# A change to a kernel

A Trainium2 kernel in Tile for eight cores. Each change is traced through the code before it is run; then its result is given, and at the end why.

## The inputs

From the reference program:

~~~python
kernel_name = 'mk_metaformer_d1_conv_nchw512_r2_ff7dfa'
~~~

The reference program's inputs, by name, type and shape, before any split over the cores:

~~~text
x: bfloat16 [4, 256, 32, 32]
L0_conv_gn_gamma: bfloat16 [256]
L0_conv_gn_beta: bfloat16 [256]
L0_conv_qkv_w: bfloat16 [768, 256, 16]
L0_conv_qkv_b: bfloat16 [768]
L0_conv_proj_w: bfloat16 [256, 256, 5]
L0_conv_proj_b: bfloat16 [256]
~~~

## The kernel

This version passes the check below. Parts that the changes do not touch are left out, as marked.

~~~python
from contextlib import ExitStack
from itertools import chain
import concourse.bass as bass
import concourse.tile as tile
from concourse import mybir
from concourse.libnrt import PhysicalAddress, logical_to_physical_core_id, get_dma_mask_from_physical
BF = mybir.dt.bfloat16
F32 = mybir.dt.float32
I32 = mybir.dt.int32
ALU = mybir.AluOpType
ACTF = mybir.ActivationFunctionType
AX = mybir.AxisListType
POOL = mybir.EngineType.Pool
PEE = mybir.EngineType.PE
ACTE = mybir.EngineType.Activation
DVEE = mybir.EngineType.DVE
SAFE = 262144.0
L = 260
NV = 258
def input_shard_spec():
    return {
        "x": ("core_a", None, None, None),
        "L0_conv_qkv_w": (("core_b", "hbm"), None, None),
        "L0_conv_qkv_b": (("core_b", "hbm"),),
    }
def _phys(arm, rank):
    base = arm.logical - arm.logical % 8
    return logical_to_physical_core_id(base + rank, arm.node_id_4, trn_type="TRN2")
def _pick(mask, taken, n):
    got = [e for e in range(16) if (mask >> e) & 1 and not (taken >> e) & 1][:n]
    assert len(got) == n
    return sum(1 << e for e in got)
def kernel(tc, ins, outs):
# ... lines 34 to 42 left out
    V, S, P, T, Y = nc.vector, nc.scalar, nc.gpsimd, nc.tensor, nc.sync
# ... lines 44 to 50 left out
    ):
        S.preload_act_table_set("natural_log_exp_and_others")
        x_sb = []
        for b in range(2):
            xt = cp.tile([128, 2, 1024], BF, name=f"x{b}")
            x_sb.append(xt)
        def load_x(b):
            for ct in range(2):
                Y.dma_start(out=x_sb[b][:, ct, :], in_=xf[b, ct * 128:(ct + 1) * 128, :])
        load_x(0)
        wn = wp.tile([128, 256, 16], BF, name="wn")
        for ch in range(2):
            Y.dma_start(out=wn[:, ch * 128:(ch + 1) * 128, :], in_=qkv_w[0:128, ch * 128:(ch + 1) * 128, :])
        gb = cp.tile([128, 2, 2], BF, name="gb")
        Y.dma_start(out=gb[:, 0, :], in_=gam[:].rearrange("(t p) -> p t", p=128))
        Y.dma_start(out=gb[:, 1, :], in_=bet[:].rearrange("(t p) -> p t", p=128))
        wvn = wp.tile([128, 128, 16], BF, name="wvn")
# ... lines 68 to 70 left out
        qb16 = cp.tile([128, 2], BF, name="qb16")
# ... lines 72 to 74 left out
        pn = wp.tile([128, 2, 256, 5], BF, name="pn")
        for ot in range(2):
            Y.dma_start(out=pn[:, ot], in_=pw_d[ot * 128:(ot + 1) * 128, :, :])
        pb16 = cp.tile([1, 256], BF, name="pb16")
# ... lines 79 to 81 left out
        xq = cp.tile([128, 2, 2, 2, 128], BF, name="xq")
# ... lines 83 to 86 left out
        ones = cp.tile([128, 1], BF, name="ones")
        P.memset(ones[:], 1.0)
        gind = cp.tile([128, 16], BF, name="gind")
# ... lines 90 to 94 left out
        eps_t = cp.tile([128, 2], F32, name="eps_t")
        P.memset(eps_t[:, 0:1], 1e-5)
        P.memset(eps_t[:, 1:2], 1e-6)
        ident = cp.tile([128, 128], BF, name="ident")
# ... lines 99 to 101 left out
        eights = cp.tile([128, 32], BF, name="eights")
        P.memset(eights[:], 8.0)
        co_t = []
        for b in range(2):
            c = cp.tile([128, 8, 6], BF, name=f"co{b}")
            P.memset(c[:, :, 4], 0.0)
            co_t.append(c)
        exp_g = cp.tile([32, 256], F32, name="exp_g")
# ... lines 110 to 114 left out
        Z, QK, KZ, VT, HB = [], [], [], [], []
        for b in range(2):
            z = cp.tile([128, 4, 2, L], BF, name=f"z{b}")
# ... lines 118 to 120 left out
        gbf = cp.tile([128, 2, 2], F32, name="gbf")
        qbf = cp.tile([128, 2], F32, name="qbf")
        iab = cp.tile([128, 2, 64], BF, name="iab")
        code = cp.tile([128, 3, 16], F32, name="code")
        mask = cp.tile([128, 3], I32, name="mask")
        code2 = cp.tile([128, 2, 24], I32, name="code2")
        pb8 = cp.tile([1, 256], BF, name="pb8")
        lsel = cp.tile([128, 128], BF, name="lsel")
        for b in range(2):
            qk = cp.tile([128, 1024], BF, name=f"qk{b}")
            kz = cp.tile([128, 1024], BF, name=f"kz{b}")
            QK.append(qk)
            KZ.append(kz)
            vt = cp.tile([128, 8, 65], BF, name=f"vt{b}")
            VT.append(vt)
            HB.append([cp.tile([64, 516], BF, name=f"hb{b}{hf}") for hf in range(2)])
        hx = [[sp.tile([128, 2, 132], BF, name=f"hx{b}{hf}") for hf in range(2)] for b in range(2)]
        gath = sp.tile([128, 2, 2, 2, 8, 128], BF, name="gath")
        glate = sp.tile([24, 8, 128], BF, name="glate")
# ... lines 140 to 151 left out
        ci = cp.tile([128, 5, 16], I32, name="ci")
# ... lines 153 to 165 left out
        def clear():
            P.tensor_copy(out=qbf[:], in_=qb16[:])
            P.tensor_scalar(out=pb8[:], in0=pb16[:], scalar1=0.125, scalar2=None, op0=ALU.mult)
            P.memset(lsel[:], 0.0)
            P.memset(gath[:].rearrange("p b c t r f -> p (b c t r f)").bitcast(I32), 0)
            P.memset(glate[:].rearrange("p r f -> p (r f)").bitcast(I32), 0)
        wqk = wp.tile([128, 2, 9, 4, 128], BF, name="wqk")
        wv = wp.tile([128, 2, 9, 2, 128], BF, name="wv")
        pT = wp.tile([128, 2, 5, 256], BF, name="pT")
        def wq_tr(ct, b1):
            ps = pp.tile([128, 8, 128], BF, name="wtr", tag="cv", bufs=4)
            for b0 in range(2):
                for j in range(4):
                    k = 4 * j + 2 * b1 + b0
                    T.transpose(ps[:, b0 * 4 + j, :], wn[:, ct * 128:(ct + 1) * 128, k], ident[:])
            return ps
        def wq_ev(ct, b1, ps, eng):
            dst = wqk[:, ct, 6 * b1:6 * b1 + 3:2].rearrange("p i j o -> p i (j o)")
            sv = ps[:].rearrange("p (i j) o -> p i (j o)", i=2)
            if eng is S:
                S.copy(out=dst, in_=sv)
            else:
                V.tensor_copy(out=dst, in_=sv)
        def wq_comb(ct):
            w = wqk[:, ct].rearrange("p i j o -> p i (j o)")
            V.tensor_tensor(out=w[:, 1:8:6], in0=w[:, 0:7:6], in1=w[:, 2:9:6], op=ALU.add)
            V.tensor_tensor(out=w[:, 4], in0=w[:, 1], in1=w[:, 7], op=ALU.add)
        def wq_comb_p(ct, o, a, c, E=P):
            w = wqk[:, ct].rearrange("p i j o -> p i (j o)")
            E.tensor_tensor(out=w[:, o], in0=w[:, a], in1=w[:, c], op=ALU.add)
        def weights_v():
            for b1 in range(2):
                ps = pp.tile([128, 8, 128], BF, name="wvt", tag="s", bufs=2)
                for b0 in range(2):
                    for sl in range(4):
                        j = (sl // 2) + 2 * (sl % 2)
                        k = 4 * j + 2 * b1 + b0
                        T.transpose(ps[:, b0 * 4 + sl, :], wvn[:, :, k], ident[:])
                for b0 in range(2):
                    i = 6 * b1 + 2 * b0
                    dst = wv[:, :, i].rearrange("p t j (h o) -> p t (j h) o", h=2)
                    sv = ps[:, b0 * 4:b0 * 4 + 4].rearrange("p s (t o) -> p t s o", t=2)
                    S.copy(out=dst, in_=sv)
                yield
            for ct in range(2):
                w = wv[:, ct].rearrange("p i j o -> p i (j o)")
                V.tensor_tensor(out=w[:, 1:8:6], in0=w[:, 0:7:6], in1=w[:, 2:9:6], op=ALU.add)
                V.tensor_tensor(out=w[:, 3:6], in0=w[:, 0:3], in1=w[:, 6:9], op=ALU.add)
        def weights_p():
            for ct in range(2):
                for k0 in (0, 4):
                    ks = list(range(k0, min(k0 + 4, 5)))
                    ps = pp.tile([128, 8, 128], BF, name="wpt", tag="s", bufs=2)
                    for i, k in enumerate(ks):
                        for ot in range(2):
                            T.transpose(ps[:, i * 2 + ot, :], pn[:, ot, ct * 128:(ct + 1) * 128, k], ident[:])
                    n = len(ks)
                    S.copy(out=pT[:, ct, k0:k0 + n, :].rearrange("p k o -> p (k o)"),
                           in_=ps[:, 0:2 * n].rearrange("p a o -> p (a o)"))
                    yield
        class Norm:
            def __init__(self, b):
                self.b, self.xs, self.z = b, x_sb[b], Z[b]
                self.co = co_t[b]
                self.xsq = kp.tile([128, 2, 1024], BF, name="xsq", tag="xsq", bufs=2)
                self.me = kp.tile([128, 8], F32, name="me", tag="me")
                self.var = kp.tile([128, 8], F32, name="var", tag="var")
                self.r = kp.tile([128, 8], F32, name="r", tag="r")
                self.nmr = kp.tile([128, 8], F32, name="nmr", tag="nmr")
                self.gs = kp.tile([128, 8, 4, 16], BF, name="gs", tag="gs")
                self.gm = kp.tile([32, 2], F32, name="gm", tag="gm")
                self.gv = kp.tile([32, 1], F32, name="gv", tag="gv")
                self.ad = kp.tile([128, 2, 2], F32, name="ad", tag="ad")
            def sq(self, ct, E):
                i, o = self.xs[:, ct], self.xsq[:, ct]
                if E is S:
                    S.activation(out=o, in_=i, func=ACTF.Square)
                else:
                    E.tensor_tensor(out=o, in0=i, in1=i, op=ALU.mult)
            def pss_mm(self, q):
                if q == 0:
                    self.pss = pp.tile([128, 2, 8], F32, name="pss", tag="av", bufs=1)
                sr = (self.xs, self.xsq)[q]
                for j in range(8):
                    for ct in range(2):
                        T.matmul(self.pss[:, q, j:j + 1], lhsT=sr[:, ct, j * 128:(j + 1) * 128], rhs=ones[:],
                                 start=ct == 0, stop=ct == 1)
            def pst_mm(self, q):
                if q == 0:
                    self.pst = pp.tile([128, 8, 4, 16], F32, name="pst", tag="ptr", bufs=1)
                sr = (self.xs, self.xsq)[q]
                for j in range(8):
                    for ct in range(2):
                        T.matmul(self.pst[:, j, 2 * q + ct, :], lhsT=sr[:, ct, j * 128:(j + 1) * 128], rhs=gind[:],
                                 start=True, stop=True)
            def sums(self):
                sm = kp.tile([128, 2, 8], F32, name="sm", tag="sm", bufs=1)
                V.tensor_reduce(out=sm[:].rearrange("p q j -> p j q"),
                                in_=self.pst[:].rearrange("p j (q t) g -> p j q (t g)", q=2), axis=AX.X, op=ALU.add)
                self.pss = sm
            def stat(self):
                me, var = self.me, self.var
                V.tensor_scalar(out=me[:], in0=self.pss[:, 0], scalar1=1.0 / 256, scalar2=None, op0=ALU.mult)
                V.tensor_tensor(out=var[:], in0=me[:], in1=me[:], op=ALU.mult)
                ex = kp.tile([128, 8], F32, name="ex", tag="ex")
                V.tensor_scalar(out=ex[:], in0=self.pss[:, 1], scalar1=1.0 / 256, scalar2=1e-6, op0=ALU.mult,
                                op1=ALU.add)
                V.tensor_tensor(out=var[:], in0=ex[:], in1=var[:], op=ALU.subtract)
                S.activation(out=self.r[:], in_=var[:], func=ACTF.Ln)
                S.activation(out=self.r[:], in_=self.r[:], func=ACTF.Exp, scale=-0.5)
            def gs_ev(self):
                S.copy(out=self.gs[:], in_=self.pst[:])
            def co_a(self):
                V.tensor_copy(out=self.co[:, :, 0], in_=self.r[:])
                V.scalar_tensor_tensor(out=self.co[:, :, 2], in0=self.me[:], scalar=-1.0, in1=self.r[:],
                                       op0=ALU.mult, op1=ALU.mult)
            def co_b(self):
                co, r, nmr = self.co, self.r, self.nmr
                V.scalar_tensor_tensor(out=nmr[:], in0=self.me[:], scalar=-1.0, in1=r[:], op0=ALU.mult, op1=ALU.mult)
                V.tensor_tensor(out=co[:, :, 5], in0=r[:], in1=r[:], op=ALU.mult)
                V.tensor_tensor(out=co[:, :, 3], in0=nmr[:], in1=nmr[:], op=ALU.mult)
                V.scalar_tensor_tensor(out=co[:, :, 1], in0=nmr[:], scalar=2.0, in1=r[:], op0=ALU.mult, op1=ALU.mult)
            def prb_mm(self, hf, q):
                if hf == 0 and q == 0:
                    self.rb = kp.tile([128, 2, 1024], BF, name="rb", tag="rb", bufs=1)
                    self.u = kp.tile([128, 2, 1024], BF, name="u", tag="u", bufs=1)
                cv = hf == 1 and self.b == 0
                prb = pp.tile([128, 512], F32, name="prb", tag="cv" if cv else "s", bufs=4 if cv else 2)
                for jj in range(4):
                    j = hf * 4 + jj
                    T.matmul(prb[:, jj * 128:(jj + 1) * 128],
                             lhsT=self.co[:, j, 2 * q:2 * q + 1].to_broadcast([128, 128]),
                             rhs=ident[:], start=True, stop=True)
                return prb
            def rb_ev(self, hf, q, prb, E):
                o = self.rb[:, q, hf * 512:(hf + 1) * 512]
                if E is S:
                    S.copy(out=o, in_=prb[:])
                else:
                    V.tensor_copy(out=o, in_=prb[:])
            def pg_mm(self):
                self.pg = pp.tile([32, 2], F32, name="pg", tag="av", bufs=1)
                n = 0
                for j in range(8):
                    for lhsT, c in ((self.gs[:, j, 0:2, :].rearrange("p t g -> p (t g)"), 0), (eights[:], 2),
                                    (self.gs[:, j, 2:4, :].rearrange("p t g -> p (t g)"), 4)):
                        T.matmul(self.pg[:], lhsT=lhsT, rhs=self.co[:, j, c:c + 2], start=n == 0, stop=n == 23)
                        n += 1
            def uh(self, hf, q):
                sl = slice(hf * 512, hf * 512 + 512)
                V.tensor_tensor(out=self.u[:, :, sl], in0=(self.u if q else self.xs)[:, :, sl],
                                in1=self.rb[:, q, sl].unsqueeze(1).to_broadcast([128, 2, 512]),
                                op=ALU.add if q else ALU.mult)
            def gm_a(self):
                V.tensor_scalar(out=self.gm[:, 0:1], in0=self.pg[:, 0:1], scalar1=1.0 / 8192, scalar2=None, op0=ALU.mult)
                V.tensor_scalar(out=self.gm[:, 1:2], in0=self.pg[:, 1:2], scalar1=1.0 / 8192, scalar2=1e-5, op0=ALU.mult,
                                op1=ALU.add)
            def gm_b(self):
                V.tensor_tensor(out=self.gv[:], in0=self.gm[:, 0:1], in1=self.gm[:, 0:1], op=ALU.mult)
            def gm_c(self):
                V.tensor_tensor(out=self.gv[:], in0=self.gm[:, 1:2], in1=self.gv[:], op=ALU.subtract)
                S.activation(out=self.gv[:], in_=self.gv[:], func=ACTF.Ln)
                S.activation(out=self.gm[:, 1:2], in_=self.gv[:], func=ACTF.Exp, scale=-0.5)
            def pe_mm(self):
                self.pe = pp.tile([128, 2, 2], F32, name="pe", tag="av", bufs=1)
                for ct in range(2):
                    T.matmul(self.pe[:, ct, :], lhsT=exp_g[:, ct * 128:(ct + 1) * 128], rhs=self.gm[:],
                             start=True, stop=True)
            def ad_op(self):
                ad, pe = self.ad, self.pe
                V.tensor_tensor(out=ad[:, 0], in0=pe[:, :, 1], in1=gbf[:, 0], op=ALU.mult)
                V.tensor_tensor(out=ad[:, 1], in0=pe[:, :, 0], in1=ad[:, 0], op=ALU.mult)
                V.tensor_tensor(out=ad[:, 1], in0=gbf[:, 1], in1=ad[:, 1], op=ALU.subtract)
            def zz(self, ct, E, a, n):
                uv = self.u[:, ct].rearrange("p (n f) -> p f n", f=4)
                sc, bi = self.ad[:, 0, ct:ct + 1], self.ad[:, 1, ct:ct + 1]
                if E is S:
                    S.activation(out=self.z[:, a:a + n, ct, 2:258], in_=uv[:, 1 + a:1 + a + n], func=ACTF.Identity,
                                 scale=sc, bias=bi)
                elif a == 3:
                    E.tensor_scalar(out=self.z[:, 3, ct, 1:257], in0=uv[:, 0], scalar1=sc, scalar2=bi,
                                    op0=ALU.mult, op1=ALU.add)
                else:
                    E.tensor_scalar(out=self.z[:, a, ct, 2:258], in0=uv[:, 1 + a], scalar1=sc, scalar2=bi,
                                    op0=ALU.mult, op1=ALU.add)
        G = {}
        def pre(b):
            z = Z[b]
            g = kp.tile([128, 9, 2, L], BF, name="g", tag="g")
            f = kp.tile([128, 2, 2, L], BF, name="f", tag="f", bufs=1)
            G[b] = [g[:, i] if i != 4 else z[:, 3] for i in range(9)]
            def sub(o, a, c):
                V.tensor_tensor(out=o, in0=a, in1=c, op=ALU.subtract)
            def sh(a):
                return a[:, :, 1:L]
            def lo(a):
                return a[:, :, 0:L - 1]
            sub(g[:, 3], z[:, 2], z[:, 3])
            sub(f[:, 0], z[:, 0], z[:, 1])
            sub(g[:, 0], f[:, 0], g[:, 3])
            yield
            sub(lo(g[:, 6]), sh(f[:, 0]), lo(g[:, 3]))
            yield
            sub(g[:, 1], z[:, 1], z[:, 3])
            sub(lo(g[:, 7]), sh(z[:, 1]), lo(z[:, 3]))
            yield
            sub(lo(g[:, 5]), sh(z[:, 0]), lo(z[:, 3]))
            sub(f[:, 1], z[:, 2], z[:, 1])
            yield
            sub(lo(g[:, 2]), lo(f[:, 1]), lo(g[:, 5]))
            sub(lo(g[:, 8]), sh(f[:, 1]), lo(g[:, 5]))
            yield
        def conv_qk(b):
            O = {}
            for i0 in (0, 1, 2):
                m1 = pp.tile([128, 256], F32, name="m1", tag="cv", bufs=4)
                mA = pp.tile([128, 2, 256], F32, name="mA", tag="cv", bufs=4)
                order = ((0, mA[:, 0]), (2, mA[:, 1]), (1, m1[:]))
                if i0 != 0 or b == 1:
                    order = (order[2], order[0], order[1])
                s1 = kp.tile([128, 256], F32, name="s1", tag="s1", bufs=2)
                for n1, (i1, dst) in enumerate(order):
                    i = 3 * i1 + i0
                    n = 0
                    for ct in range(2):
                        for j in range(4):
                            T.matmul(dst, lhsT=wqk[:, ct, i, j, :], rhs=G[b][i][:, ct, j:j + 256],
                                     start=n == 0, stop=n == 7)
                            n += 1
                    if i1 == 1:
                        if i0 == 1:
                            S.activation(out=s1[:], in_=m1[:], func=ACTF.Identity, bias=qbf[:, 0:1])
                        else:
                            S.copy(out=s1[:], in_=m1[:])
                    if n1 != 2:
                        yield
                o = kp.tile([128, 2, 256], F32, name=f"o{i0}", tag=f"o{i0}", bufs=1)
                V.tensor_tensor(out=o[:], in0=mA[:], in1=s1[:].unsqueeze(1).to_broadcast([128, 2, 256]), op=ALU.add)
                O[i0] = o
                if i0 != 0:
                    a0 = i0 - 1
                    for half, dstt, E in ((0, QK[b], V), (1, KZ[b], V)):
                        ps = slice(half * 64, half * 64 + 64)
                        dv = dstt[0:64, :].rearrange("p (n a c) -> p c a n", a=2, c=2)[:, a0]
                        E.tensor_tensor(out=dv, in0=O[2 * a0][ps], in1=O[1][ps], op=ALU.add)
                yield
        VAB = {}
        def conv_v(b):
            vab = kp.tile([128, 1032], BF, name="vab", tag="vab")
            VAB[b] = vab
            O = {}
            for i0 in (1, 0, 2):
                mt = {}
                for i1 in (1, 0, 2):
                    i = 3 * i1 + i0
                    mt[i1] = pp.tile([128, NV], F32, name=f"mv{i1}", tag="cv", bufs=4)
                    n = 0
                    for ct in range(2):
                        for j in range(2):
                            T.matmul(mt[i1][:], lhsT=wv[:, ct, i, j, :], rhs=G[b][i][:, ct, j:j + NV],
                                     start=n == 0, stop=n == 3)
                            n += 1
                    if i1 == 1:
                        s1 = kp.tile([128, NV], F32, name="s1v", tag="s1", bufs=2)
                        o = kp.tile([128, 2, NV], F32, name=f"ov{i0}", tag=f"o{i0}", bufs=1)
                        O[i0] = o
                        if i0 == 1:
                            S.activation(out=s1[:], in_=mt[1][:], func=ACTF.Identity, bias=qbf[:, 1:2])
                        else:
                            S.copy(out=s1[:], in_=mt[1][:])
                    else:
                        V.tensor_tensor(out=o[:, i1 // 2], in0=mt[i1][:], in1=s1[:], op=ALU.add)
                    if i1 != 2:
                        yield
                if i0 != 1:
                    a0 = 0 if i0 == 0 else 1
                    dv = vab[:].rearrange("p (n a c) -> p c a n", a=2, c=2)[:, a0]
                    V.tensor_tensor(out=dv, in0=o[:], in1=O[1][:], op=ALU.add)
                yield
        SQ = {}
        def squares(b, a0):
            if a0 == 0:
                sq = kp.tile([128, 2, 1024], BF, name="sq", tag=("u", "rb")[b], bufs=1)
                SQ[b] = sq
            for q, a in ((0, QK[b]), (1, KZ[b])):
                o = SQ[b][:, q].rearrange("p (n a c) -> p c a n", a=2, c=2)[:, a0]
                i = a[:].rearrange("p (n a c) -> p c a n", a=2, c=2)[:, a0]
                if a0 == 0:
                    P.tensor_tensor(out=o, in0=i, in1=i, op=ALU.mult)
                else:
                    S.activation(out=o, in_=i, func=ACTF.Square)
        mxn = cp.tile([128, 2, 2], BF, name="mxn")
        flag = cp.tile([1, 1], I32, name="flag")
        def bound1(b):
            pn2 = pp.tile([128, 2, 8], F32, name="pn2", tag="av", bufs=1)
            for q in range(2):
                for j in range(8):
                    T.matmul(pn2[:, q, j:j + 1], lhsT=SQ[b][:, q, j * 128:(j + 1) * 128], rhs=ones[:],
                             start=True, stop=True)
            V.tensor_reduce(out=mxn[:, b], in_=pn2[:], axis=AX.X, op=ALU.max)
        def bound2():
            pr = pp.tile([1, 4, 128], F32, name="pr", tag="av", bufs=1)
            for i in range(4):
                T.matmul(pr[:, i, :], lhsT=mxn[:, i // 2, i % 2:i % 2 + 1], rhs=ident[:], start=True, stop=True)
            m4 = kp.tile([1, 2, 2], F32, name="m4", tag="m4")
            V.tensor_reduce(out=m4[:].rearrange("p a b -> p (a b)"), in_=pr[:], axis=AX.X, op=ALU.max)
            m2 = kp.tile([1, 2], F32, name="m2", tag="m2")
            V.tensor_tensor(out=m2[:], in0=m4[:, :, 0], in1=m4[:, :, 1], op=ALU.mult)
            m1 = kp.tile([1, 1], F32, name="mm", tag="mm")
            V.tensor_tensor(out=m1[:], in0=m2[:, 0:1], in1=m2[:, 1:2], op=ALU.max)
            V.tensor_scalar(out=flag[:], in0=m1[:], scalar1=SAFE, scalar2=None, op0=ALU.is_gt)
        def true_max():
            f = nc.values_load(flag[0:1, 0:1], engines=[PEE, DVEE], min_val=0, max_val=1,
                               skip_runtime_bounds_check_because="a comparison writes 0 or 1")
            with tc.If(f > 0):
                for b in range(2):
                    mh = kp.tile([128, 8, 2], F32, name="mh", tag="mh", bufs=1)
                    for t in range(8):
                        for h in range(2):
                            ps = pp.tile([128, 512], F32, name="fs", tag="s", bufs=2)
                            T.matmul(ps[:], lhsT=QK[b][:, t * 128:(t + 1) * 128], rhs=KZ[b][:, h * 512:(h + 1) * 512],
                                     start=True, stop=True)
                            V.tensor_reduce(out=mh[:, t, h:h + 1], in_=ps[:], axis=AX.X, op=ALU.max)
                    mb = kp.tile([128, 8], BF, name="mb", tag="mb", bufs=1)
                    V.tensor_reduce(out=mb[:], in_=mh[:], axis=AX.X, op=ALU.max)
                    for h in range(2):
                        pm = pp.tile([128, 512], F32, name="pm", tag="s", bufs=2)
                        for t in range(4):
                            V.tensor_copy(out=lsel[:, 64:65], in_=mb[:, h * 4 + t:h * 4 + t + 1])
                            T.matmul(pm[:, t * 128:(t + 1) * 128], lhsT=lsel[:], rhs=ident[:], start=True, stop=True)
                        V.tensor_scalar(out=QK[b][64:65, h * 512:(h + 1) * 512], in0=pm[64:65, :], scalar1=-1.0,
                                        scalar2=None, op0=ALU.mult)
        def vtrans(b):
            pv = pp.tile([128, 8, 64], F32, name="pv", tag="ptr", bufs=1)
            for s in range(8):
                T.matmul(pv[:, s, :], lhsT=VAB[b][:, s * 128:s * 128 + 128], rhs=iab[:, 0], start=True, stop=False)
                T.matmul(pv[:, s, :], lhsT=VAB[b][:, s * 128 + 8:s * 128 + 136], rhs=iab[:, 1], start=False, stop=True)
            V.tensor_copy(out=VT[b][:, :, 0:64], in_=pv[:])
        PT = {}
        def scores(b, hf):
            pt = kp.tile([128, 8, 512], BF, name="pt", tag="pt", bufs=3)
            PT[b, hf] = pt
            for s in range(8):
                late = (b == 1 or hf == 1 and s > 4) and s % 2 == 1
                ps = pp.tile([128, 512], F32, name="sc", tag="cv" if late else "s", bufs=4 if late else 2)
                T.matmul(ps[:], lhsT=KZ[b][:, s * 128:(s + 1) * 128], rhs=QK[b][:, hf * 512:(hf + 1) * 512],
                         start=True, stop=True)
                S.activation(out=pt[:, s, :], in_=ps[:], func=ACTF.Exp, scale=0.125)
                yield
        def attend(b, hf):
            pt = PT[b, hf]
            pa = pp.tile([128, 4, 65], F32, name="pa", tag="av", bufs=1)
            for t in range(4):
# ... lines 519 to 521 left out
                if t < 3:
                    yield
            rec = kp.tile([128, 4], F32, name="rec", tag="rec")
            V.reciprocal(out=rec[:], in_=pa[:, :, 64])
            ht = kp.tile([128, 4, 64], BF, name="ht", tag="ht")
            V.tensor_tensor(out=ht[:], in0=pa[:, :, 0:64], in1=rec[:].unsqueeze(2).to_broadcast([128, 4, 64]),
                            op=ALU.mult)
            yield
            ph = pp.tile([64, 512], BF, name="ph", tag="ptr", bufs=1)
            for t in range(4):
                T.transpose(ph[:, t * 128:(t + 1) * 128], ht[:, t, :], ident[:])
            V.tensor_copy(out=HB[b][hf][:, 2:514], in_=ph[:])
            if hf == 0:
                V.tensor_copy(out=HB[b][1][:, 0:2], in_=ph[:, 510:512])
            yield
        def extra(b):
            pe2 = pp.tile([128, 8, 2], F32, name="pe2", tag="ptr", bufs=1)
            for s in range(8):
                T.matmul(pe2[:, s, :], lhsT=KZ[b][:, s * 128:(s + 1) * 128], rhs=QK[b][:, 512:514], start=True, stop=True)
            pt2 = kp.tile([128, 8, 2], BF, name="pt2", tag="pt2", bufs=1)
            S.activation(out=pt2[:], in_=pe2[:], func=ACTF.Exp, scale=0.125)
            yield
            pa2 = pp.tile([2, 65], F32, name="pa2", tag="ptr", bufs=1)
            for s in range(8):
                T.matmul(pa2[:], lhsT=pt2[:, s, :], rhs=VT[b][:, s, :], start=s == 0, stop=s == 7)
            rec2 = kp.tile([2, 1], F32, name="rec2", tag="rec2", bufs=1)
            V.reciprocal(out=rec2[:], in_=pa2[:, 64:65])
            ht2 = kp.tile([2, 64], BF, name="ht2", tag="ht2", bufs=1)
            V.tensor_scalar(out=ht2[:], in0=pa2[:, 0:64], scalar1=rec2[:], scalar2=None, op0=ALU.mult)
            yield
            ph2 = pp.tile([64, 2], BF, name="ph2", tag="ptr", bufs=1)
            T.transpose(ph2[:], ht2[:], ident[0:2, 0:2])
            V.tensor_copy(out=HB[b][0][:, 514:516], in_=ph2[:])
            yield
        RES = {}
        def resid(b):
            res = kp.tile([128, 2, 256], F32, name="res", tag="res", bufs=1)
            rr = kp.tile([128, 2, 4], F32, name="rr", tag="rr")
            pxp = pp.tile([128, 2, 256], BF, name="pxp", tag=("ptr", "av")[b], bufs=1)
            px = kp.tile([128, 2, 256], BF, name="px", tag="px")
            for tt in range(2):
                for ct in range(2):
                    T.transpose(pxp[:, tt, ct * 128:(ct + 1) * 128], xq[:, ct, b, tt, :], ident[:])
            V.tensor_copy(out=px[:], in_=pxp[:])
            yield
            for tt in range(2):
                bs = kp.tile([128, 6], F32, name="bs", tag="bs")
                V.bn_stats(out=bs[:], in_=px[:, tt])
                V.bn_aggr(out=rr[:, tt, 0:2], in_=bs[:])
            S.activation(out=rr[:, :, 2], in_=rr[:, :, 1], func=ACTF.Ln, bias=eps_t[:, 1:2])
            S.activation(out=rr[:, :, 2], in_=rr[:, :, 2], func=ACTF.Exp, scale=-0.5)
            yield
            V.scalar_tensor_tensor(out=rr[:, :, 3], in0=rr[:, :, 0], scalar=-1.0, in1=rr[:, :, 2],
                                   op0=ALU.mult, op1=ALU.mult)
            V.tensor_scalar(out=rr[:, :, 2], in0=rr[:, :, 2], scalar1=1.0, scalar2=None, op0=ALU.add)
            for tt in range(2):
                V.tensor_scalar(out=res[:, tt], in0=px[:, tt], scalar1=rr[:, tt, 2:3], scalar2=rr[:, tt, 3:4],
                                op0=ALU.mult, op1=ALU.add)
            yield
            hl = kp.tile([128, 2, 2, 256], BF, name="hl", tag="hl")
            RES[b] = hl
            V.tensor_copy(out=hl[:, 0], in_=res[:])
            V.tensor_tensor(out=hl[:, 1], in0=res[:], in1=hl[:, 0], op=ALU.subtract)
            yield
        PO = {}
        GRP = [(0, (0,)), (0, (1,)), (1, (0,)), (1, (1,))]
        def proj(g):
            b, hfs = GRP[g]
            po = pp.tile([128, len(hfs), 256], F32, name="po", tag="cv", bufs=4)
            PO[g] = po
            for tt, hf in enumerate(hfs):
                T.matmul(po[:, tt, :], lhsT=eights[0:1, 0:1].to_broadcast([1, 128]), rhs=pb8[0:1, :], start=tt == 0,
                         stop=False, skip_group_check=True)
                for i in range(2):
                    T.matmul(po[:, tt, :], lhsT=ident[:], rhs=RES[b][:, i, hf, :], start=False, stop=False,
                             skip_group_check=True)
            yield
            for tt, hf in enumerate(hfs):
                n = 0
                for ct in range(2):
                    for k in range(5):
                        T.matmul(po[:, tt, :], lhsT=hx[b][hf][:, ct, k:k + 128], rhs=pT[:, ct, k, :],
                                 start=False, stop=n == 9, skip_group_check=True)
                        n += 1
                    yield
        OG = {}
        def ffn(g):
# ... lines 609 to 611 left out
            def tl(shape, dt, name):
                return kp.tile(shape, dt, name=name, tag=name, bufs=2)
# ... lines 614 to 617 left out
            V.bn_aggr(out=mv[:], in_=bs[:])
            S.activation(out=rr[:], in_=mv[:, 1:2], func=ACTF.Ln, bias=eps_t[:, 0:1])
            S.activation(out=rr[:], in_=rr[:], func=ACTF.Exp, scale=-0.5)
            nr = tl([128, 2], F32, "nr")
            nn = tl([128, 64], F32, "nn")
# ... lines 623 to 625 left out
            V.tensor_scalar(out=nr[:, 0:1], in0=rr[:], scalar1=1.0, scalar2=None, op0=ALU.add)
            yield
            hp = tl([128, 4], F32, "hp")
            fl = tl([128, 2], I32, "fl")
# ... lines 630 to 642 left out
            o16 = tl([128, 256], BF, "o16")
            S.activation(out=o16[:], in_=t[:, 0], func=ACTF.Identity, scale=nr[:, 0:1], bias=nr[:, 1:2])
            rg = tl([128, 24], BF if split else F32, "rgs" if split else "rg")
            S.activation(out=rg[:], in_=t[:, 0, 64:88], func=ACTF.Identity, scale=nr[:, 0:1], bias=nr[:, 1:2])
            sh = tl([128, 3], I32, "sh")
            V.tensor_tensor(out=sh[:, 0:1], in0=ix[:, 0:1], in1=ix[:, 1:2], op=ALU.bitwise_or)
# ... lines 649 to 657 left out
            if split:
                dg = tl([128, 128], BF, "dg")
                S.activation(out=dg[:], in_=ident[:], func=ACTF.Copy, scale=act[:, 0:1])
            else:
                e = tl([128, 24], BF, "e")
                V.tensor_tensor(out=e[:], in0=eq[:, 0], in1=eq[:, 1], op=ALU.add)
                V.scalar_tensor_tensor(out=o16[:, 64:88], in0=e[:], scalar=act[:, 0:1], in1=rg[:], op0=ALU.mult,
                                       op1=ALU.add)
            yield
            og = tl([128, 2, 1, 128], BF, "og")
            ol = tl([24, 1, 128], BF, "ol") if split else None
            OG[g] = og, ol
            pf = pp.tile([128, 2, 128], BF, name="pf", tag="ptr", bufs=1)
            for ct in range(2):
                T.transpose(pf[:, ct], o16[:, ct * 128:(ct + 1) * 128], ident[:])
            S.copy(out=og[:, :, 0], in_=pf[:])
            yield
            if not split:
                return
            pl = pp.tile([24, 128], F32, name="pl", tag="av", bufs=1)
# ... lines 678 to 680 left out
            V.tensor_copy(out=ol[:, 0], in_=pl[:])
            yield
        if True:
            def send_h(g):
# ... lines 685 to 702 left out
            def send_o(g, late):
# ... lines 704 to 706 left out
                for arm in tc.SwitchCoreId([POOL]):
# ... lines 708 to 712 left out
                        parts = [(og[:, tt], glate[:, r, :]) for tt, hf in enumerate(hfs)]
                    else:
                        parts = [(og[:, ct, tt], gath[:, b, ct, hf, r, :]) for ct in range(2) for tt, hf in enumerate(hfs)]
                    tr, taken = [], 0
                    for sr, dst in parts:
                        mm = _pick(m, taken, bin(m).count("1") // len(parts))
                        taken |= mm
                        tr.append(bass.RemoteDMATransfer(
                            dma_engine_mask=mm, src=sr,
                            dst=bass.Dst(dst, rid=pa.rid, pnc=pa.pnc, write_sem=sem.sem)))
                    cc.remote_dma_fused(tr)
                    if r == 0:
                        tot = sum(bin(get_dma_mask_from_physical(_phys(arm, s), pd)).count("1") for s in range(8))
                        cc.wait_inc(sem, tot, acquire=[glate[:]] if late else [gath[:, b, :, hf] for hf in hfs])
            def store(g, c0, c1, eng):
                b, hfs = GRP[g]
                for hf in hfs:
                    ov = out.rearrange("(a b) c h w -> b c a (h w)", a=2)[b, c0:c1, :, hf * 512:hf * 512 + 512]
                    if (c0, c1) == (64, 88):
                        sv = glate[:]
                    else:
                        sv = gath[c0 % 128:(c1 - 1) % 128 + 1, b, c0 // 128, hf]
                    eng.dma_start(out=ov, in_=sv.rearrange("p (a q) f -> p a (q f)", a=2))
            def run(g):
                for _ in g:
                    pass
            def step(g, n=1):
                for _ in range(n):
                    next(g, None)
            def warm(n):
                w = pp.tile([128, 512], F32, name="warm", tag="cv", bufs=4)
                for i in range(n):
                    T.matmul(w[:], lhsT=ident[:], rhs=x_sb[0][:, 0, 0:512], start=True, stop=True)
            A, B = Norm(0), Norm(1)
            p0, p1 = pre(0), pre(1)
            with tc.manual_schedule(engines={PEE, DVEE, ACTE, POOL}):
                A.sq(0, V)
                A.sq(1, V)
                A.pss_mm(0)
                A.pss_mm(1)
                A.pst_mm(0)
                A.pst_mm(1)
                A.stat()
                A.gs_ev()
                A.co_a()
                b00 = A.prb_mm(0, 0)
                b01 = A.prb_mm(0, 1)
                b10 = A.prb_mm(1, 0)
                b11 = A.prb_mm(1, 1)
                A.co_b()
                A.rb_ev(0, 0, b00, S)
                A.rb_ev(0, 1, b01, S)
                A.rb_ev(1, 0, b10, S)
                A.rb_ev(1, 1, b11, S)
                A.pg_mm()
                A.uh(0, 0)
                A.uh(0, 1)
                A.gm_a()
                A.uh(1, 0)
                A.gm_b()
                A.gm_c()
                w00 = wq_tr(0, 0)
                wq_ev(0, 0, w00, S)
                A.pe_mm()
                w10 = wq_tr(1, 0)
                A.uh(1, 1)
                A.ad_op()
                for ct in range(2):
                    A.zz(ct, S, 0, 2)
                    A.zz(ct, P, 2, 1)
                    A.zz(ct, V, 3, 1)
                w01 = wq_tr(0, 1)
                w11 = wq_tr(1, 1)
                wq_ev(1, 0, w10, V)
                wq_ev(0, 1, w01, S)
                wq_ev(1, 1, w11, S)
                B.sq(0, P)
                step(p0)
                warm(3)
                wq_comb_p(0, 3, 0, 6)
                wq_comb_p(1, 3, 0, 6)
                step(p0)
                B.sq(1, S)
                clear()
                wq_comb(0)
                wq_comb(1)
                run(p0)
                wq_comb_p(0, 5, 2, 8, V)
                wq_comb_p(1, 5, 2, 8, V)
            with tc.manual_schedule(engines={PEE}), ExitStack() as stack:
                wvg = weights_v()
                c0, c1 = conv_qk(0), conv_qk(1)
                step(c0, 3)
                B.pst_mm(0)
                B.pst_mm(1)
                B.sums()
                B.gs_ev()
                B.stat()
                B.co_a()
                step(c0)
                bb = [B.prb_mm(0, 0), B.prb_mm(0, 1)]
                B.rb_ev(0, 0, bb[0], S)
                B.rb_ev(0, 1, bb[1], S)
                B.co_b()
                step(c0)
                bb = [B.prb_mm(1, 0), B.prb_mm(1, 1)]
                B.rb_ev(1, 0, bb[0], S)
                B.rb_ev(1, 1, bb[1], S)
                B.uh(0, 0)
                B.uh(0, 1)
                B.pg_mm()
                B.gm_a()
                B.gm_b()
                B.gm_c()
                B.uh(1, 0)
                B.uh(1, 1)
                cc = stack.enter_context(tc.collective(replica_groups=[list(range(8))], sems=9,
                                                       shared_outs=[t[:] for t in (*hx[0], *hx[1], gath, glate)]))
                step(c0)
                B.pe_mm()
                B.ad_op()
                for ct in range(2):
                    B.zz(ct, S, 0, 3)
                    B.zz(ct, V, 3, 1)
                step(p1, 3)
                run(c0)
                run(p1)
                wpg = weights_p()
                r0, r1 = resid(0), resid(1)
                squares(0, 0)
                squares(0, 1)
                step(c1)
                step(wvg)
                step(c1)
                step(wvg)
                step(c1)
                step(wvg)
                step(wpg)
                step(c1)
                step(wpg)
                step(c1)
                run(wpg)
                step(c1)
                squares(1, 0)
                step(c1, 2)
                run(c1)
                squares(1, 1)
                bound1(0)
                v0, v1 = conv_v(0), conv_v(1)
                step(v0, 5)
                bound1(1)
                step(v0)
                bound2()
                run(v0)
                step(v1, 2)
                vtrans(0)
                true_max()
                bg = chain(scores(0, 0), scores(0, 1), scores(1, 0), scores(1, 1))
                a0, a1, a2, a3 = attend(0, 0), attend(0, 1), attend(1, 0), attend(1, 1)
                ex0, ex1 = extra(0), extra(1)
                f0, f1, f2, f3 = ffn(0), ffn(1), ffn(2), ffn(3)
                q0, q1, q2, q3 = proj(0), proj(1), proj(2), proj(3)
                step(r0)
                step(r1)
                step(bg, 2)
                for i in range(7):
                    step(v1)
                    step(bg, 1 + i % 2)
                    step(r0 if i < 3 else r1)
                    if i in (2, 4, 6):
                        step(ex0)
                step(bg)
                step(a0, 2)
                step(bg)
                step(a0, 2)
                step(bg)
                vtrans(1)
                step(bg)
                run(a0)
                send_h(0)
                step(bg)
                step(a1, 2)
                step(bg)
                step(a1, 2)
                step(bg, 2)
                step(ex1)
                run(a1)
                send_h(1)
                step(bg)
                step(q0)
                step(ex1)
                step(bg, 2)
                run(ex1)
                step(q0)
                step(bg)
                step(a2)
                run(q0)
                step(bg)
                step(a2)
                step(q1)
                step(bg)
                step(a2)
                step(q1)
                step(bg)
                step(a2)
                run(q1)
                step(bg)
                run(a2)
                send_h(2)
                run(bg)
                step(f0, 2)
                step(q2)
                step(a3, 2)
                run(f0)
                send_o(0, 0)
                store(0, 128, 256, Y)
                store(0, 0, 128, Y)
                step(a3, 2)
                step(f1, 2)
                run(a3)
                send_h(3)
                step(q2)
                run(f1)
                send_o(1, 0)
                store(1, 128, 256, Y)
                store(1, 0, 128, Y)
                run(q2)
                step(q3)
                step(f2, 2)
                step(q3)
                run(f2)
                send_o(2, 0)
                store(2, 128, 256, Y)
                store(2, 0, 128, Y)
                run(q3)
                step(f3, 3)
                send_o(3, 0)
                store(3, 128, 256, Y)
                store(3, 0, 64, S)
                store(3, 88, 128, Y)
                run(f3)
                send_o(3, 1)
                store(3, 64, 88, S)
~~~

## The check

Each version is built for the chip and then run in the instruction-level simulator with its race detector on. The run must end, and the outputs must be finite and agree with the reference within bounds. A version can fail by a data race, a semaphore race, a deadlock, NaN or inf, wrong values, a read of memory that it has not written, or a refusal by the build. The simulator fills memory that was never written with NaN and refuses most reads of bytes that still belong to an earlier tile. Tile gives a tile its slot at its first write; tiles of one tag take their slots in the order in which the code first writes them, while other ready work may be reordered; a deadlock over slots is found when the kernel is built. The race detector takes semaphore waits and drains, with what follows from them, as order. Queue order serves between TensorE's matmuls and transposes, except in the row-tile case below; on another engine it does not order a compute instruction's write after an earlier compute instruction's read, whatever the distance. It also counts as data races, when nothing orders them, two engines on one PSUM bank and 32-partition quadrant, reads included; two matmuls from different row tiles of one tiling mode into one bank and quadrant; and two Pool instructions in which different Q7 cores both read or both write the same 16 partitions, the cores being counted from each operand's start partition. A wait on an engine's compute instruction covers its earlier compute instructions. Most reads of SBUF or PSUM bytes last written under another tensor's name are refused, padding included.

## Change 1, to the kernel above

~~~diff
--- before.py
+++ after.py
@@ -272,11 +272,11 @@
                                 op1=ALU.add)
                 V.tensor_tensor(out=var[:], in0=ex[:], in1=var[:], op=ALU.subtract)
                 S.activation(out=self.r[:], in_=var[:], func=ACTF.Ln)
+                S.activation(out=self.co[:, :, 0], in_=self.r[:], func=ACTF.Exp, scale=-0.5)
                 S.activation(out=self.r[:], in_=self.r[:], func=ACTF.Exp, scale=-0.5)
             def gs_ev(self):
                 S.copy(out=self.gs[:], in_=self.pst[:])
             def co_a(self):
-                V.tensor_copy(out=self.co[:, :, 0], in_=self.r[:])
                 V.scalar_tensor_tensor(out=self.co[:, :, 2], in0=self.me[:], scalar=-1.0, in1=self.r[:],
                                        op0=ALU.mult, op1=ALU.mult)
             def co_b(self):
@@ -367,6 +367,7 @@
             sub(lo(g[:, 6]), sh(f[:, 0]), lo(g[:, 3]))
             yield
             sub(g[:, 1], z[:, 1], z[:, 3])
+            yield
             sub(lo(g[:, 7]), sh(z[:, 1]), lo(z[:, 3]))
             yield
             sub(lo(g[:, 5]), sh(z[:, 0]), lo(z[:, 3]))
@@ -381,7 +382,7 @@
                 m1 = pp.tile([128, 256], F32, name="m1", tag="cv", bufs=4)
                 mA = pp.tile([128, 2, 256], F32, name="mA", tag="cv", bufs=4)
                 order = ((0, mA[:, 0]), (2, mA[:, 1]), (1, m1[:]))
-                if i0 != 0 or b == 1:
+                if b == 1 or i0 == 2:
                     order = (order[2], order[0], order[1])
                 s1 = kp.tile([128, 256], F32, name="s1", tag="s1", bufs=2)
                 for n1, (i1, dst) in enumerate(order):
@@ -768,13 +769,13 @@
                 A.uh(0, 0)
                 A.uh(0, 1)
                 A.gm_a()
-                A.uh(1, 0)
                 A.gm_b()
                 A.gm_c()
+                A.uh(1, 0)
                 w00 = wq_tr(0, 0)
                 wq_ev(0, 0, w00, S)
+                w10 = wq_tr(1, 0)
                 A.pe_mm()
-                w10 = wq_tr(1, 0)
                 A.uh(1, 1)
                 A.ad_op()
                 for ct in range(2):
@@ -788,20 +789,26 @@
                 wq_ev(1, 1, w11, S)
                 B.sq(0, P)
                 step(p0)
-                warm(3)
-                wq_comb_p(0, 3, 0, 6)
-                wq_comb_p(1, 3, 0, 6)
-                step(p0)
+                warm(2)
                 B.sq(1, S)
                 clear()
-                wq_comb(0)
-                wq_comb(1)
+                step(p0)
+                wq_comb_p(0, 1, 0, 2, V)
+                wq_comb_p(1, 1, 0, 2, V)
+                step(p0)
+                wq_comb_p(0, 3, 0, 6, V)
+                wq_comb_p(1, 3, 0, 6, V)
+                step(p0)
+                for o, a, c in ((7, 6, 8), (4, 1, 7)):
+                    wq_comb_p(0, o, a, c, V)
+                    wq_comb_p(1, o, a, c, V)
                 run(p0)
                 wq_comb_p(0, 5, 2, 8, V)
                 wq_comb_p(1, 5, 2, 8, V)
             with tc.manual_schedule(engines={PEE}), ExitStack() as stack:
                 wvg = weights_v()
                 c0, c1 = conv_qk(0), conv_qk(1)
+                v0, v1 = conv_v(0), conv_v(1)
                 step(c0, 3)
                 B.pst_mm(0)
                 B.pst_mm(1)
@@ -810,16 +817,22 @@
                 B.stat()
                 B.co_a()
                 step(c0)
+                step(wvg)
+                step(c0)
+                step(wvg)
+                step(c0)
                 bb = [B.prb_mm(0, 0), B.prb_mm(0, 1)]
                 B.rb_ev(0, 0, bb[0], S)
                 B.rb_ev(0, 1, bb[1], S)
                 B.co_b()
+                B.uh(0, 0)
+                B.uh(0, 1)
                 step(c0)
+                step(wvg)
                 bb = [B.prb_mm(1, 0), B.prb_mm(1, 1)]
                 B.rb_ev(1, 0, bb[0], S)
                 B.rb_ev(1, 1, bb[1], S)
-                B.uh(0, 0)
-                B.uh(0, 1)
+                step(c0)
                 B.pg_mm()
                 B.gm_a()
                 B.gm_b()
@@ -828,25 +841,21 @@
                 B.uh(1, 1)
                 cc = stack.enter_context(tc.collective(replica_groups=[list(range(8))], sems=9,
                                                        shared_outs=[t[:] for t in (*hx[0], *hx[1], gath, glate)]))
-                step(c0)
+                run(c0)
+                step(v0, 2)
                 B.pe_mm()
                 B.ad_op()
                 for ct in range(2):
                     B.zz(ct, S, 0, 3)
                     B.zz(ct, V, 3, 1)
-                step(p1, 3)
-                run(c0)
+                step(p1, 4)
+                run(v0)
                 run(p1)
                 wpg = weights_p()
                 r0, r1 = resid(0), resid(1)
                 squares(0, 0)
                 squares(0, 1)
                 step(c1)
-                step(wvg)
-                step(c1)
-                step(wvg)
-                step(c1)
-                step(wvg)
                 step(wpg)
                 step(c1)
                 step(wpg)
@@ -858,12 +867,10 @@
                 run(c1)
                 squares(1, 1)
                 bound1(0)
-                v0, v1 = conv_v(0), conv_v(1)
-                step(v0, 5)
+                step(v1, 2)
                 bound1(1)
-                step(v0)
+                step(v1)
                 bound2()
-                run(v0)
                 step(v1, 2)
                 vtrans(0)
                 true_max()
@@ -876,7 +883,8 @@
                 step(r1)
                 step(bg, 2)
                 for i in range(7):
-                    step(v1)
+                    if i < 5:
+                        step(v1)
                     step(bg, 1 + i % 2)
                     step(r0 if i < 3 else r1)
                     if i in (2, 4, 6):
~~~

### Trace

1. The hunks, in order.
- `stat`/`co_a`: column 0 of `co` (bf16, [128,8,6]) is now written by a ScalarE `Exp` from `r`; the VectorE copy is gone.
- `pre`: one more `yield`, between `g[:, 1]` and `g[:, 7]`.
- `conv_qk`: for b=0, i0=1 the order becomes mA[0], mA[1], m1 (tag "cv", 4 slots).
- First block: `A.gm_b`, `A.gm_c` go before `A.uh(1, 0)`; `w10` (tag "cv") goes before `A.pe_mm` (tag "av").
- Weight sums: `wq_comb` and the Pool `wq_comb_p` calls become VectorE calls between steps of `p0`; `warm(2)`; `clear()` moves up.
- Second block: `wvg` (tag "s") moves among the c0 steps; `B.uh(0, *)` moves up; `prb_mm` comes later.
- `run(c0)`, `v0` and `p1` are reordered, with v0 ahead of c1 (tags "cv", "s1", "o0" to "o2", "vab").
- v1 starts earlier; the loop steps it only for `i < 5`.

2. Column 0 of `co`. `r` holds Ln(var) after the first activation. The added line writes exp(-0.5·Ln var) to `self.co[:, :, 0]`, and only then does the next line overwrite `r` in place. Is the value the same as before? The old path was an fp32 Exp, then a rounding copy to bf16. The new path computes the same Exp in fp32 and rounds on output. The Trainium skill's ScalarE page gives fp32 internal compute and allows bf16 operands, and Exp shares a table set with Ln, the preloaded one. The write to `r` follows a read of `r` on the same engine; queue order is not enough there, but both accesses are to a Tile tile, so Tile records the WAR and makes the wait.

3. Readers of that column. `prb_mm(·, 0)` reads `co[:, j, 0:1]`, and `pg_mm` reads `co[:, j, 0:2]`, `2:4` and `4:6`. Writers: 0 ScalarE in `stat`; 2 `co_a`; 1, 3 and 5 `co_b`; 4 the Pool memset. For A, `stat` precedes the `prb_mm` calls and `co_b` precedes `pg_mm`. For B, `B.co_b()` comes long before `B.pg_mm()`. All six columns have a writer ahead of their reader.

4. Manual order in block one, for a cycle. VectorE: `uh(0,0)`, `uh(0,1)`, `gm_a`, `gm_b`, the subtraction of `gm_c`, `uh(1,0)`. `gm_a` needs `pg_mm`, which needs `gs` and `co_b`, both earlier on their queues. ScalarE: four `rb_ev`, Ln, Exp, then `wq_ev(0,0)`. TensorE: `pg_mm`, w00, w10, `pe_mm`, w01, w11. "cv" first writes are b10, b11, w00, w10 (four slots filled), then w01 and w11 need b10 and b11, freed by `rb_ev(1, *)`, which stand earlier on ScalarE. `pe_mm` needs the Exp of `gm_c` and the single "av" slot, freed when `gm_a` has read `pg`. `w10` waits for nothing that `pe_mm` produces. Every edge points backwards.

5. The warm tile is the seventh "cv" tile and takes the slot of w00 once `wq_ev(0, 0, w00, S)` has read it. m1 and mA of conv follow into slots of w10, w01, w11 and the warm tile, all with evacuations placed before. Two matmuls rather than three change no value, since `w` is never read.

6. Weight sums. `wq_ev` writes indices 0, 2 (b1=0) and 6, 8 (b1=1) for both ct. New calls: 1=0+2, 3=0+6, then 7=6+8 and 4=1+7, and last 5=2+8. The loop tuple has (7,6,8) before (4,1,7), and each is done for both ct, so 7 and 1 exist when 4 is formed. Old values were 1=0+2, 7=6+8, 4=1+7: the same formulas. All nine indices are written. Bf16 SBUF adds starting at partition 0 are legal on VectorE.

7. Steps of `p0`. It now has six yields: (g3,f0,g0), g6, g1, g7, (g5,f1), (g2,g8). Four single steps in block one, at `step(p0)`, reach g7; `run(p0)` gives the rest before block two reads `G[0]`. For p1, `step(p1, 4)` and `run(p1)` likewise finish before `step(c1)`.

8. `clear()` earlier: Pool's queue is `zz` twice, `B.sq(0, P)`, then the clear instructions. These start at partition 0, so the Q7 cores line up with their own partitions. `qbf` is written well before conv reads it as bias.

9. The mA order in `conv_qk(0)`, i0=1. mA[:,0] and mA[:,1] share a bank; the group for i1=0 ends at n=7 before the group for i1=2 issues `start`, whose clear touches only bits and not the finished data. m1 last sets s1, and the addition follows. i0=1 still takes the bias branch, being keyed on `i0 == 1`. For i0=2 m1 is first, as before. First writes for "cv": mA,m1; mA,m1; m1,mA; the fifth takes i0=0's m1, freed by the copy into s1, which waits only on i0=0 matmuls.

10. `wvg`, three steps: psum b1=0; psum b1=1; the VectorE sums. All three fall before `step(v0, 2)`, so `wv` is whole. "s" order: A's b00, b01, then wvt, wvt, then B's four prb; each has a ScalarE evacuation that depends only on earlier matmuls.

11. `B.uh(0, 0)` and `(0, 1)` read `rb[:, q, 0:512]`, written by `rb_ev(0, 0)` and `rb_ev(0, 1)` just above. `u` has one slot: B's first write waits for A's, freed by A.zz in block one. `rb` waits for A.uh(1,1), also there. SQ[0] takes "u" after `B.zz`, SQ[1] takes "rb" later. No early reuse.

12. c0 steps: 3, then 1+1+1 (i0=1 complete at six), 1, 1, then `run(c0)`: nine yields. v0 follows, with tags "o0" to "o2" at one slot each. Could conv_v's o1 wait for something later on TensorE? The conv_qk(0) tiles die with the QK/KZ additions of i0=2, and those matmuls precede v0. c1 then follows `run(v0)`, and v1 follows `run(c1)`. The users never interleave.

13. "av" among v0: `pe_mm` follows `step(v0, 2)`; it needs B.pg read by `gm_a`, not any v0 result. B.zz needs `pe`. The G[1] tile "g" coexists with G[0] as it did when p1 ran ahead of v0.

14. v1: 2+1+2=5 steps, then up to 5 in the loop. It has nine yields, so all is done at i=3; `vtrans(1)` is later. Does vab of b=1 evict vab of b=0? Its first write is at step 6 (end of i0=0), after `vtrans(0)` in the code, so one slot would suffice. The fifth step, before `true_max`, leaves s1, o1 and o0 open over the `If`; the `If` uses "s", "mh" and "mb" only, so no slot inside it waits on v1.

15. Bound chain: pn2, pn2, pr keep their "av" order, and `squares(1, 1)` precedes `bound1(1)`. Bodies of attend, extra, ffn, proj and the sends are not altered, those of attend, ffn and the sends being partly left out.

16. Weighing. No fault followed. The riskiest access is the early conv_v(0) over the single-slot "o" tags, closed by `run(c0)` standing before `step(v0, 2)` and `run(v0)` before `step(c1)`. Next is the read of `r` before its in-place Exp, which Tile tracks. The forecast is a pass.

Verdict before the run: it passes the check (chance of passing: 90 in 100).

### Result

The version read memory that it had not written, or went out of bounds.

~~~text
concourse.bass_interp.WorkerFailure: Worker process crashed during simulation: 1 (exit code 1), 2 (exit code 1), 3 (exit code 1), 4 (exit code 1), 5 (exit code 1), 6 (exit code 1), 7 (exit code 1), 8 (exit code 1)
Worker 1 raised RuntimeError: Attempt to read data for sbuf tensor qk1_184 (id: 38) accessed memory that's partially uninitialized
(The other workers' errors are in this exception's `raised`, and on stderr.)
~~~

## Trying a fix

Worker 1's message names `qk1_184`, id 38, partially uninitialized: `QK[1]`. The crash line lists workers 1 to 8. `conv_qk` yields three times per `i0`; the columns with a=0 are written only in its sixth step, those with a=1 in its ninth. `squares(1, 0)` reads the a=0 columns. Before the change six `step(c1)` calls preceded it. The change removed the three `step(wvg)` lines and, with them, two `step(c1)` lines, leaving four, which reach only i0=1's first group. No writer then precedes the read in the code, so no dependency can help. The repair must supply the two missing steps; they go directly before the reader. `squares(0, *)` follows `run(c0)`, `squares(1, 1)` follows `run(c1)`, and `vtrans(1)` follows ten v1 steps.

~~~diff
--- before.py
+++ after.py
@@ -862,5 +862,5 @@
                 step(c1)
                 run(wpg)
-                step(c1)
+                step(c1, 3)
                 squares(1, 0)
                 step(c1, 2)
~~~

Six steps of c1 now precede `squares(1, 0)`, so both a=0 additions into `QK[1]` and `KZ[1]` come first; two more and `run(c1)` reach nine. No tile or slot is added, and the c1 tiles keep their order. What remains is a fault that the first one hid, in the early v0 and v1 or around the `If`; recounting steps and single-slot tags shows none. Chance of passing: 91 in 100.

The patched version passed the check.

The run confirms that two missing `c1` steps were the whole fault that the check sees; no chip ran the patched version. The patch cures it. It leaves the interleaving with `wpg` as the change had it; the first `step(c1)` after `squares(0, 1)` could be widened instead. The "a=0" columns are misnamed: `"p (n a c) -> p c a n"` with `[:, a0]` fixes c, so c=0. "No writer" is too wide: left-out lines may write part of `QK[1]`, such as rows 64 to 127, and the message says only that part of what was read was unwritten. The printed additions write rows 0 to 63.

## Why change 1 failed

The check's rule decides: most reads of unwritten memory are refused, the one in `squares(1, 0)` among them, and Tile waits only for writes issued earlier in the code. Six `c1` steps protected the read before. On a chip it could go wrong too (not run): squares of stale values would enter `bound1(1)`, so `flag` could be raised needlessly, or left at 0 when `true_max` is needed; where the true bound is far below `SAFE` the output might still be right.

The trace in hindsight. Step 15 is true as far as it goes, but it stops short. It says "`squares(1, 1)` precedes `bound1(1)`" and never asks whether `squares(1, 0)` follows the write of its operands. Steps 7, 12 and 14 counted the yields of `p0`, `c0` and `v1` and the steps of `p1`, but `c1` was never counted, although the diff deletes two `step(c1)` lines. Step 1 lists `wvg` as moving and does not list those lost steps. The count needs printed lines only: `if n1 != 2`, the closing `yield` and `if i0 != 0:`.

Step 16's "No fault followed" is therefore false: it rested on an unvisited place. Step 5's "all with evacuations placed before" does not hold for the warm tile, which is never read; only its own matmuls hold that slot, so this slip does no harm. The yield and step counts in steps 7, 10, 12 and 14 hold, and the patched version passed with them unchanged.

To carry over. When a change deletes or moves `step` calls of a generator, recount every generator it touches up to each later reader of its results. Tile makes a reader wait only for writes that the code issues before it.
